# A change to a kernel

A Trainium2 kernel in raw Bass. Each change is traced through the code before it is run; then its result is given, and at the end why.

## The inputs

From the reference program:

~~~python
kernel_name = 'mk_recurrent_d1_jaxref_r8_9545c3'
~~~

The reference program's inputs, by name, type and shape:

~~~text
L0_attn_qkv: float32 [2, 1024, 256]
L0_attn_in_proj: float32 [768, 256]
L0_attn_in_proj_bias: float32 [768]
L0_attn_out_w: float32 [256, 256]
L0_attn_out_b: float32 [256]
L0_attn_alibi_slopes: float32 [16]
L0_ffn_w_norm: float32 [256]
L0_ffn_w_router: float32 [256, 32]
L0_ffn_w_gate: float32 [32, 256, 176]
L0_ffn_w_up: float32 [32, 256, 176]
L0_ffn_w_down: float32 [32, 176, 256]
L0_ffn_sw_gate: float32 [256, 704]
L0_ffn_sw_up: float32 [256, 704]
L0_ffn_sw_down: float32 [704, 256]
L0_ffn_w_shared_gate: float32 [256, 1]
~~~

## The kernel

This version passes the check below. Parts that the changes do not touch are left out, as marked.

~~~python
from contextlib import ExitStack
import concourse.bass as bass
from concourse import mybir
F32 = mybir.dt.float32
BF16 = mybir.dt.bfloat16
I32 = mybir.dt.int32
U32 = mybir.dt.uint32
ALU = mybir.AluOpType
ACT = mybir.ActivationFunctionType
AX_X = mybir.AxisListType.X
P = 128
B, S, D = 2, 1024, 256
T = B * S
NT = T // P
NQ = S // P
KC = D // P
H = 16
# ... lines 18 to 26 left out
LN_SLOPE = -0.6931471805599453 / (1 << 23)
LN_BASE = 0.6931471805599453 * (127 - 0.0430)
LN_EPS, RMS_EPS = 1e-5, 1e-6
UNITS = B * H
SLOTS = 4
SPLIT_ROWS = 6 * DH
SHIFT = SPLIT_ROWS
ROWS = SHIFT + 3 + 12
# ... lines 35 to 47 stand in the diff
    return s * (s + 1) // 2 * P
def build(nc, x, in_proj, in_b, out_w, out_b, slopes, w_norm, w_router, w_gate, w_up, w_down,
          sw_gate, sw_up, sw_down, w_sg, out):
    ctx = ExitStack()
    with ctx:
        def sb(name, shape, dt=F32):
            return ctx.enter_context(nc.sbuf_tensor(name, shape, dt))
        def sem(name):
            return ctx.enter_context(nc.semaphore(name))
# ... lines 57 to 60 left out
        slot_table = dram("slot_table", (CAP * E, 4), I32)
        q_parts = dram("q_parts", (3, B * D, S), BF16)
        k_parts = dram("k_parts", (3, B * D, S), BF16)
        q_alibi = dram("q_alibi", (UNITS, 15, S), BF16)
        k_alibi = dram("k_alibi", (UNITS, 15, S), BF16)
        att_rows = dram("att_rows", (B * D, S))
        XN = sb("XN", [P, NT, D])
        STACKS = sb("STACKS", [P, 2 * SLOTS, S], BF16)
# ... lines 69 to 74 left out
        VS = sb("VS", [P, UNITS, NQ * DH])
# ... lines 76 to 85 left out
        QS = [STACKS[:, r, :] for r in range(SLOTS)]
# ... lines 87 to 104 left out
        IDB = sb("IDB", [P, P], BF16)
# ... lines 106 to 141 left out
        DI = sb("DI", [P, TOPK, NT], I32)
        RWS = sb("RWS", [P, NT, TOPK, 4], I32)
        TI = sb("TI", [P, E, 4], I32)
        TABS = sb("TABS", [P, E * 4], I32)
        TS = sb("TS", [P, KC, NT])
        XS = sb("XS", [P, KC, B, NQ])
        XS2 = sb("XS2", [P, KC, B, NQ])
# ... lines 149 to 159 stand in the diff
        XET = sb("XET", [P, KC, P])
        IDX = sb("IDX", [P, SLOTS, 4], I32)
        RT = sb("RT", [P, BLK])
        HE = sb("HE", [FE, 2, CAP])
# ... lines 164 to 168 left out
        PSB = ctx.enter_context(nc.psum_tensor("PSB", [P, 8, 512], F32))
        psf = PSB[:, :, :].rearrange("p a n -> p (a n)")
# ... lines 171 to 207 left out
        stack_loaded = [sem(f"stack_loaded{r}") for r in range(SLOTS)]
        expert_loaded = [sem(f"expert_loaded{r}") for r in range(SLOTS)]
        p1_ready = sem("p1_ready")
        max_ready = sem("max_ready")
        exp1_done = sem("exp1_done")
        p2_ready = sem("p2_ready")
        exp2_done = sem("exp2_done")
# ... lines 215 to 219 left out
        seed_ready = sem("seed_ready")
        seed_exp = sem("seed_exp")
        c_chain = sem("c_chain")
        c_parts_ready = sem("c_parts_ready")
        c_rows_ready = sem("c_rows_ready")
        aux_ready = [sem(f"aux_ready{b}") for b in range(2)]
        shared_out = sem("shared_out")
        tanh_ready = sem("tanh_ready")
        silu_chain = sem("silu_chain")
        silu_done = sem("silu_done")
# ... lines 230 to 244 left out
        def bank(n):
            return PSB[:, n % 8, :]
        class Link:
            def __init__(self, eng, semaphore):
                self.eng, self.semaphore, self.n = eng, semaphore, 0
            def __call__(self, ins):
                self.n += 1
                ins.then_inc(self.semaphore, 1)
                self.eng.wait_ge(self.semaphore, self.n)
        def hold(eng, semaphore, count):
            eng.wait_ge(semaphore, count)
            eng.sem_inc(held, 1)
        def unit(it, k, per=1, add=0):
            return it * (SLOTS * per) + (per * k + add)
# ... lines 259 to 279 stand in the diff
                return ye_ready, unit(it, k, 1, 1)
            if task != GU and k % SLOTS == 3:
# ... lines 282 to 294 stand in the diff
            x_t = x.rearrange("b (t p) d -> p (b t) d", p=P)
            for g in range(4):
                sp.dma_start(XN[:, 4 * g:4 * g + 4, :], x_t[:, 4 * g:4 * g + 4, :]).then_inc(x_loaded[g], 16)
            sp.dma_start(INW, in_proj.rearrange("(a p) d -> p a d", p=P)).then_inc(w_loaded, 16)
# ... lines 299 to 318 left out
            for b in range(B):
                qa = q_alibi[b * H:(b + 1) * H, 3:15].rearrange("h (p r) s -> h p r s", r=4)
                ka = k_alibi[b * H:(b + 1) * H, 3:15].rearrange("h (p r) s -> h p r s", r=4)
                for dst, r, src in ((qa, 0, None), (qa, 2, None), (ka, 1, None), (ka, 3, None),
                                    (ka, 0, 0), (ka, 2, 1), (qa, 1, 2), (qa, 3, 3)):
                    source = SROW if src is None else \
# ... lines 325 to 348 left out
            def load_unit(u_head, u, slot):
                for dst, rows in ((QS, q_parts), (KS, k_parts)):
                    one = (rows[:, bass.ds(u_head, DH), :])
                    t = dst[slot]
                    if dst is QS:
# ... lines 354 to 356 left out
                    for r, part in plan:
                        sp.dma_start(t[r * DH:(r + 1) * DH, :], one[part]).then_inc(stack_loaded[slot], 16)
                sp.dma_start(QS[slot][SHIFT:ROWS, :], q_alibi[bass.ds(u, 1)].rearrange("a r s -> (a r) s"))\
                    .then_inc(stack_loaded[slot], 16)
                sp.dma_start(KS[slot][SHIFT:ROWS, :], k_alibi[bass.ds(u, 1)].rearrange("a r s -> (a r) s"))\
                    .then_inc(stack_loaded[slot], 16)
# ... lines 363 to 370 left out
            def phase(it, k):
                hold(sp, p2_ready, unit(it, k, NQ))
                bank_, before = aux(it, k - 1, DN)
                hold(sp, aux_ready[bank_], before + 1)
                load_unit(unit(it, k, DH, 3 * DH), unit(it, k, 1, 3), (k + 3) % SLOTS)
                store_heads(it, k - 1)
            def store_heads(it, k):
                hold(sp, o_evacuated, unit(it, k, 1, 1))
# ... lines 379 to 385 left out
            with sp.Fori(0, UNITS // SLOTS - 1) as it:
                for k in range(1, SLOTS + 1):
                    phase(it, k)
            for k in range(SLOTS):
                store_heads(UNITS // SLOTS - 1, k)
            for r in range(SLOTS):
                sp.wait_ge(o_stored[r], 64 * (UNITS // SLOTS + 1))
            sp.dma_start(ATTS, att_rows.rearrange("(b a p) t -> p b a t", b=B, p=P)).then_inc(fin_loaded, 16)
            sp.wait_ge(pv_done, UNITS * NQ)
            sp.dma_start(X, x_t).then_inc(fin_loaded, 16)
            sp.wait_ge(moe_added, 16 * UNITS)
# ... lines 397 to 403 left out
        def _(pe):
# ... lines 405 to 417 left out
            for base, src_t, ready in ((XN0, XN, xn_ready), (XF0, XF, xf_ready)):
                for g in range(8):
                    o = begin(base + g)
                    pe.wait_ge(ready, 2 * g + 2)
# ... lines 422 to 476 left out
                                  start=(a == 0), stop=False)
                    ins = pe.matmul(oo, BVR[:, DH * h:DH * h + 2 * DH], CNT[:, :, c:NQ - c:NQ - 1 - 2 * c],
                                    start=False, stop=True)
# ... lines 480 to 499 stand in the diff
                    c1 = min(c0 + 512, w)
                    pe.matmul(psf[:, base + c0:base + c1], q, KS[slot][0:ROWS, c0:c1],
# ... lines 502 to 514 stand in the diff
                key = KS[slot][0:ROWS, j * P:(j + 1) * P]
                for c0 in range(0, w, 512):
                    c1 = min(c0 + 512, w)
                    pe.matmul(psf[:, base + c0:base + c1], key, QS[slot][0:ROWS, j * P + c0:j * P + c1],
                              start=True, stop=(c0 > 0), skip_group_check=True)
                pe.matmul(psf[:, base:base + P], IDB[:, :], MK[:, :],
                          start=False, stop=True, skip_group_check=True).then_inc(p2_ready, 1)
            def values(it, k, s):
                j = step_tile(s)
                par = k % 2
# ... lines 525 to 528 left out
                probs = PB[:, par, prob_offset(s):prob_offset(s) + (s + 1) * P].rearrange("p (t q) -> p t q", q=P)
                for c in (3, 2, 1, 0):
# ... lines 531 to 533 left out
                    o = PSB[32 * c:32 * c + 32, O_BANK, 0:2 * P].rearrange("p (t q) -> p t q", q=P)
                    v = VH[:, par, j, :]
                    if c >= j:
                        ins = pe.matmul(o, v, probs[:, c - j:far - j + 1:far - c, :],
                                        start=False, stop=(j == 0), skip_group_check=True)
                    else:
                        ins = pe.matmul(o[:, 1, :], v, probs[:, far - j, :],
# ... lines 541 to 561 stand in the diff
                for c in range(KC):
                    ins = pe.transpose(o[:, c * P:(c + 1) * P], XE[:, k % 2, c * P:(c + 1) * P], IDF[:, :])
                ins.then_inc(ready, 1)
            def expert_up(it, k, o, ready):
                slot = k % SLOTS
                pe.wait_ge(expert_loaded[slot], turn(it, k, SLOTS, 48, 48))
# ... lines 568 to 574 left out
                ins.then_inc(ready, 1)
            def expert_down(it, k, o, ready):
                slot = k % SLOTS
                pe.wait_ge(silu_done, silu(it, k, GU) + 1)
                for f in range(2):
                    ins = pe.matmul(o[:, 0:D], HE[:, f, :], WD[slot][:, f, :], start=(f == 0), stop=(f == 1))
                ins.then_inc(ready, 1)
            def shared(it, k, task, part, last):
                slot, which = k % SLOTS, 0 if task == SA else 1
                b, _ = aux(it, k, aux_index(task, last))
                o, ready = PSB[:, AUX + b, :], aux_ready[b]
                if part == 0:
                    aux_begin(it, k, task, last)
                if slot < 3:
                    ch = 2 * slot + which
                    m = FSZ[ch]
                    if ch == 0 and part == 0:
                        pe.wait_ge(block_ready, turn(it, k, SLOTS, 1, 1))
# ... lines 593 to 596 left out
                else:
                    if which == 0 and part == 0:
                        pe.wait_ge(silu_done, silu(it, k, GU))
                    for ch in range(3 * part, 3 * part + 3):
                        m = FSZ[ch]
                        ins = pe.matmul(o[:, 0:D], HS[0:m, ch, which * P:(which + 1) * P], SWD[0:m, ch, :],
# ... lines 603 to 637 stand in the diff
            expert_down(UNITS // SLOTS - 1, SLOTS - 1, *aux_begin(UNITS // SLOTS - 1, SLOTS - 1, DN, True))
            pe.wait_ge(fin_loaded, 48)
            pe.wait_ge(o_evacuated, UNITS)
            pe.wait_ge(exp2_done, UNITS * NQ)
            for g in range(NT // 2):
                for a in range(2):
                    t = 2 * g + a
                    b, tb = t // NQ, t % NQ
                    for c in range(KC):
                        ins = pe.matmul(PSB[:, g, a * D:(a + 1) * D], ATTS[:, b, c, tb * P:(tb + 1) * P],
# ... lines 648 to 650 left out
        def _(act):
            def task(n):
# ... lines 653 to 658 left out
            for m in range(3):
                n = W0 + m
                evacuate(n, WIT[:, :, 2 * m * P:(2 * m + 2) * P].rearrange("p c (a m) -> p a c m", a=2),
                         task(n).rearrange("p (a c m) -> p a c m", a=2, c=KC))
            evacuate(W0 + 3, OWT[:, :, :].rearrange("p c (a m) -> p a c m", a=2),
                     task(W0 + 3).rearrange("p (a c m) -> p a c m", a=2, c=KC))
# ... lines 665 to 673 left out
            for base, dst in ((XN0, XNT), (XF0, XFT)):
                for g in range(8):
                    n = base + g
                    evacuate(n, dst[:, :, 2 * g * P:(2 * g + 2) * P].rearrange("p c (a m) -> p a c m", a=2),
                             task(n).rearrange("p (a c m) -> p a c m", a=2, c=KC))
            for g in range(2):
                n = R0 + g
                evacuate(n, LG[:, 8 * g:8 * g + 8, :],
                         task(n).rearrange("p (t e) -> p t e", e=64)[:, :, 0:E + 1])
            def qk(b):
                for j in range(8):
                    n, i, m = (QK0 if b == 0 else QK1) + j, 8 * b + j, j % 4
                    o = task(n)
# ... lines 687 to 691 left out
            act.activation(LE[:, :, :], LS0[:, :, :], ACT.Exp).then_inc(router_exp, 1)
            act.activation(W4E[:, :, :], W4[:, :, :], ACT.Exp).then_inc(router_exp, 1)
            act.activation(SGE[:, :], LG[:, :, E], ACT.Tanh, scale=0.5).then_inc(router_exp, 1)
            qk(0)
            qk(1)
            o = task(U0)
            act.activation(UL[:, :, :].rearrange("p (b h) s -> p h b s", b=B),
# ... lines 699 to 708 stand in the diff
                base = P2_BANK[s] * 512
                if s == 0 and k >= 1:
                    act.wait_ge(pv_done, unit(it, k, NQ, 1 - NQ))
# ... lines 712 to 721 stand in the diff
                return PSB[:, AUX + b, :]
            def tanh_gate(it, k, a, task_, rows):
                z = silu_index(k, task_)
                o = aux_task(it, k, a)
                if z >= 2:
                    act.wait_ge(silu_done, silu(it, k, task_) - 1)
                act.activation(ET[0:rows, z % 2, :], o[0:rows, 0:BLK], ACT.Tanh, scale=0.5)\
                    .then_inc(tanh_ready, 1)
            def shared(it, k, a, task_):
                which = 0 if task_ == SA else 1
# ... lines 732 to 734 left out
                else:
                    o = aux_task(it, k, a)
                    t = turn(it, k, SLOTS, 2, which)
# ... lines 738 to 747 stand in the diff
                if k >= 1:
                    act.wait_ge(ye_free, unit(it, k))
# ... lines 750 to 777 stand in the diff
                act.wait_ge(fin_z, g + 1)
                e = XFT[:, :, :].rearrange("p c n -> p (c n)")[:, 512 * g:512 * (g + 1)]
                act.activation(e, XN[:, 2 * g:2 * g + 2, :].rearrange("p a d -> p (a d)"), ACT.Tanh, scale=0.5).then_inc(fin_e, 1)
        @block.vector
        def _(dve):
            link = Link(dve, dve_self)
            def root(stats, n):
                dve.wait_ge(sqrt_ready, n)
                link(dve.reciprocal(stats[:, 2, :], stats[:, 1, :]))
                link(dve.tensor_tensor(stats[:, 3, :], stats[:, 2, :], stats[:, 2, :], ALU.mult))
                link(dve.tensor_tensor(stats[:, 4, :], stats[:, 3, :], stats[:, 0, :], ALU.mult))
                link(dve.tensor_scalar(stats[:, 3, :], stats[:, 4, :], -0.5, 1.5, ALU.mult, ALU.add))
                link(dve.tensor_tensor(stats[:, 5, :], stats[:, 3, :], stats[:, 2, :], ALU.mult))
# ... lines 791 to 803 left out
            dve.tensor_scalar(NRM[:, 0, :], MV[:, :, 1], LN_EPS, None, ALU.add).then_inc(stat_ready, 1)
# ... lines 805 to 807 left out
            link(dve.tensor_tensor(SLR[:, 0:1], SL[:, :], SLB[:, 0:1], ALU.subtract))
            link(dve.tensor_copy(SLB[:, 1:2], SLR[:, 0:1]))
            link(dve.tensor_tensor(SLR[:, 1:2], SLR[:, 0:1], SLB[:, 1:2], ALU.subtract))
            link(dve.tensor_copy(SLB[:, 2:3], SLR[:, 1:2]))
            link(dve.tensor_copy(SLP[:, :], SLB[:, :]))
            for p in range(3):
                ins = dve.tensor_scalar(SROW[:, p, :], ONER, SLP[:, p:p + 1], None, ALU.mult)
# ... lines 815 to 818 left out
            for t in range(NT):
                dve.tensor_scalar(XN[:, t, :], XN[:, t, :], MV[:, t, 0:1], NRM[:, 5, t:t + 1],
                                  ALU.subtract, ALU.mult).then_inc(xn_ready, 1)
            dve.wait_ge(row_loaded, 80)
            link(dve.tensor_scalar(BQS[:, 0:2], BQK[:, 0:2], SCALE, None, ALU.mult))
            link(dve.tensor_copy(BQS[:, 2:4], BQK[:, 2:4]))
            dve.wait_ge(ss_ready, NT)
            dve.tensor_scalar(NR2[:, 0, :], SS[:, :], 1.0 / D, RMS_EPS, ALU.mult, ALU.add).then_inc(stat_ready, 1)
# ... lines 827 to 829 left out
            for t in range(NT):
                dve.scalar_tensor_tensor(out=XF[:, t, :], in0=XN[:, t, :], scalar=NR2[:, 5, t:t + 1],
                                         in1=WN[:, :], op0=ALU.mult, op1=ALU.mult).then_inc(xf_ready, 1)
# ... lines 833 to 838 left out
            link(dve.tensor_tensor(LS0[:, :, :], LG[:, :, 0:E], V8[:, :, 0:1].broadcast_to([P, NT, E]), ALU.subtract))
            link(dve.tensor_tensor(W4[:, :, :], V8[:, :, 0:TOPK], V8[:, :, 0:1].broadcast_to([P, NT, TOPK]),
                                   ALU.subtract))
# ... lines 842 to 856 left out
            link(dve.tensor_tensor(PROD[:, :, 0:2, :], OH[:, :, 0:2, :], OH[:, :, 2:4, :], ALU.add))
            link(dve.tensor_tensor(MB[:, :, :], PROD[:, :, 0, :], PROD[:, :, 1, :], ALU.add))
            link(dve.memset(MC[:, 0, :], 0.0))
            for t in range(1, NT):
                ins = dve.tensor_tensor(MC[:, t, :], MC[:, t - 1, :], MB[:, t - 1, :], ALU.add)
# ... lines 862 to 864 left out
            def qk_split(b):
                for j in range(8):
# ... lines 867 to 872 left out
                    link(dve.tensor_tensor(QV[r], QV[r], SPL[r][:, 0, :], ALU.subtract))
                    link(dve.tensor_copy(SPL[r][:, 1, :], QV[r]))
                    dve.tensor_tensor(SPL[r][:, 2, :], QV[r], SPL[r][:, 1, :], ALU.subtract).then_inc(split_ready, 1)
            dve.wait_ge(router_exp, 3)
            link(dve.tensor_reduce(ZS[:, :], LE[:, :, :], AX_X, ALU.add))
            link(dve.reciprocal(ZR[:, :], ZS[:, :]))
            dve.wait_ge(token_ids, 3)
            link(dve.tensor_tensor(RWS[:, :, :, 1].bitcast(F32), W4E[:, :, :],
                                   ZR[:, :].unsqueeze(2).broadcast_to([P, NT, TOPK]), ALU.mult))
            link(dve.tensor_scalar(SG[:, :], SGE[:, :], 0.5, 0.5, ALU.mult, ALU.add))
            pos = bank(POS0).rearrange("p (t e) -> p t e", e=E)
            dve.wait_ge(pro_ready[POS0 % 8], POS0 // 8 + 1)
            dve.tensor_tensor(PROD, OH, pos.unsqueeze(2).broadcast_to([P, NT, TOPK, E]), ALU.mult)\
                .then_inc(pro_free[POS0 % 8], 1)
            dve.wait_ge(pro_free[POS0 % 8], POS0 // 8 + 1)
            link(dve.tensor_reduce(PK[:, :, :], PROD, AX_X, ALU.add))
            link(dve.tensor_scalar(BAD[:, :, :], PK[:, :, :], float(CAP), float(CAP * E), ALU.is_ge, ALU.mult))
            link(dve.scalar_tensor_tensor(out=DST[:, :, :], in0=PK[:, :, :], scalar=float(E), in1=IDXF[:, :, :],
                                          op0=ALU.mult, op1=ALU.add))
            link(dve.tensor_tensor(DST2[:, :, :], DST[:, :, :], BAD[:, :, :], ALU.add))
# ... lines 893 to 896 left out
            link(dve.tensor_reduce(TS[:, :, :], XNT[:, :, :].rearrange("p c (t q) -> p c t q", q=P), AX_X, ALU.add))
            ts = TS[:, :, :].rearrange("p c (b t) -> p c b t", b=B)
            link(dve.memset(XS[:, :, :, NQ - 1], 0.0))
            for t in reversed(range(NQ - 1)):
                link(dve.tensor_tensor(XS[:, :, :, t], XS[:, :, :, t + 1], ts[:, :, :, t + 1], ALU.add))
            dve.tensor_scalar(XS2[:, :, :, :], XS[:, :, :, :], FLOOR, None, ALU.mult).then_inc(tsum_ready, 1)
            qk_split(1)
            dve.wait_ge(alibi_stored, 16 * 10 * B)
            for g in range(8):
                n = V0 + g
                dve.wait_ge(pro_ready[n % 8], n // 8 + 1)
                for a in range(2):
                    t = 2 * g + a
                    b = t // NQ
                    ins = dve.tensor_tensor(VS[:, b * H:(b + 1) * H, DH * (t % NQ):DH * (t % NQ + 1)],
                                            bank(n)[:, a * D:(a + 1) * D].rearrange("p (h d) -> p h d", d=DH),
                                            BV[:, :].rearrange("p (h d) -> p h d", d=DH), ALU.add)
                    if a == 0:
# ... lines 915 to 937 stand in the diff
                n = silu(it, k, task_)
                psum = PSB[0:rows, AUX + b, :]
                dve.wait_ge(tanh_ready, n + 1)
                dve.scalar_tensor_tensor(out=RT[0:rows, :], in0=ET[0:rows, z % 2, :], scalar=1.0,
                                         in1=psum[:, 0:BLK], op0=ALU.add, op1=ALU.mult).then_inc(silu_chain, 1)
                dve.wait_ge(silu_chain, n + 1)
                dve.scalar_tensor_tensor(out=dst, in0=RT[0:rows, :], scalar=0.5, in1=psum[:, BLK:2 * BLK],
                                         op0=ALU.mult, op1=ALU.mult).then_inc(silu_done, 1)
            def shared(it, k, a, task_):
# ... lines 947 to 949 left out
                ch = 2 * slot + (0 if task_ == SA else 1)
                if ch == 0 and k >= SLOTS:
                    b, before = aux(it, k - 1, SB)
                    dve.wait_ge(aux_ready[b], before + 1)
                silu_up(it, k, a, task_, HS[0:FSZ[ch], ch, :], FSZ[ch])
            def evacuate_heads(it, k):
                slot = k % SLOTS
                dve.wait_ge(pv_done, unit(it, k, NQ, NQ))
                dve.wait_ge(o_stored[slot], turn(it, k, SLOTS, 64, 64))
                u = unit(it, k)
# ... lines 960 to 994 stand in the diff
            evacuate_heads(UNITS // SLOTS - 1, SLOTS - 1)
            dve.wait_ge(fin_loaded, 48)
            dve.wait_ge(ye_ready, UNITS)
# ... lines 998 to 1003 left out
            for g in range(NT // 2):
                c = slice(512 * g, 512 * (g + 1))
                dve.tensor_tensor(zf[:, c], zf[:, c], shf[:, c], ALU.add).then_inc(fin_z, 1)
            for g in range(NT // 2):
# ... lines 1008 to 1010 left out
                fin(dve.scalar_tensor_tensor(out=zf[:, c], in0=ef[:, c], scalar=1.0, in1=zf[:, c],
                                             op0=ALU.add, op1=ALU.mult))
                fin(dve.tensor_tensor(vf[:, 0:512].rearrange("p (a d) -> p a d", a=2),
                                      PSB[:, g, :].rearrange("p (a d) -> p a d", a=2),
                                      OB[:, :].unsqueeze(1).broadcast_to([P, 2, D]), ALU.add))
                fin(dve.scalar_tensor_tensor(out=vf[:, 512:1024], in0=vf[:, 0:512], scalar=0.5, in1=zf[:, c],
                                             op0=ALU.mult, op1=ALU.mult))
                dve.tensor_tensor(xall[:, c], xall[:, c], vf[:, 512:1024], ALU.add).then_inc(fin_out, 1)
                dve.wait_ge(fin_out, g + 1)
        @block.gpsimd
        def _(pool):
            link = Link(pool, pool_self)
            link(pool.memset(IDF[:, :], 0.0))
            link(pool.memset(IDB[:, :], 0.0))
# ... lines 1025 to 1031 left out
            pool.affine_select(out=IDB[:, :], in_=IDB[:, :], compare_op=ALU.not_equal, fill=1.0, base=0,
# ... lines 1033 to 1050 left out
            pool.tensor_scalar(CNT[:, :, :], CNT[:, :, :], FLOOR, None, ALU.mult).then_inc(const_ready, 1)
            pool.memset(VH[:, :, :, :], 0.0).then_inc(const_ready, 1)
            link(pool.memset(TI[:, :, :], 0))
            pool.iota(TI[:, :, 2], [[0, E]], base=T, channel_multiplier=1).then_inc(table_tile, 1)
            link(pool.memset(RWS[:, :, :, 3], 0))
# ... lines 1056 to 1095 stand in the diff
                for kk in range(TOPK):
                    pool.indirect_dma_start(
                        out=slot_table, out_offset=bass.IndirectOffsetOnAxis(ap=DI[:, kk, t:t + 1], axis=0),
                        in_=RWS[:, t, kk, :], in_offset=None, bounds_check=CAP * E - 1, oob_is_err=False)\
# ... lines 1100 to 1107 stand in the diff
            for n in range(V0, V0 + 8):
                pool.wait_ge(pro_free[n % 8], n // 8 + 1)
            def sbuf_cols(tile, start, n):
                return tile[:, start:start + n] if isinstance(start, int) else tile[:, bass.ds(start, n)]
            def prepare(it, k):
                slot, par = k % SLOTS, k % 2
                if k >= 2:
                    hold(pool, pv_done, unit(it, k, NQ, -NQ))
                vflat = VS[:, :, :].rearrange("p u n -> p (u n)")
                pool.tensor_copy(VH[:, par, :, 0:DH],
                                 sbuf_cols(vflat, unit(it, k, NQ * DH), NQ * DH)
                                 .rearrange("p (t d) -> p t d", d=DH)).then_inc(v_ready, 1)
                pool.tensor_copy(IDX[:, slot, :], sbuf_cols(TABS, unit(it, k, 4), 4)).then_inc(idx_ready, 1)
                hold(pool, idx_ready, unit(it, k, 1, 1))
                if k >= 2:
                    hold(pool, xet_ready, unit(it, k, 1, -1))
                pool.indirect_dma_start(
                    out=XE[:, par, :], out_offset=None, in_=xf_rows,
                    in_offset=bass.IndirectOffsetOnAxis(ap=IDX[:, slot, 0:1].bitcast(U32), axis=0),
                    bounds_check=T - 1, oob_is_err=False).then_inc(xe_loaded[par], 16)
            def copy_block(it, k):
                c0 = turn(it, k, SLOTS, BLK)
                src = XFT[:, :, c0:c0 + BLK] if isinstance(c0, int) else XFT[:, :, bass.ds(c0, BLK)]
                pool.tensor_copy(XFB[:, :, :], src).then_inc(block_ready, 1)
            def copy_scales(it, k):
                if k >= SLOTS:
                    hold(pool, *aux_done(it, k - 1, SB))
                pool.tensor_copy(SGB[:, :], sbuf_cols(SG, turn(it, k, SLOTS, 2), 2)).then_inc(scale_ready, 1)
            def scatter(it, k):
                slot, par = k % SLOTS, k % 2
                hold(pool, ye_ready, unit(it, k, 1, 1))
                if k >= 1:
                    hold(pool, moe_added, unit(it, k, 16))
                pool.sem_inc(ye_free, 1)
                pool.indirect_dma_start(
                    out=moe_rows, out_offset=bass.IndirectOffsetOnAxis(ap=IDX[:, slot, 2:3].bitcast(U32), axis=0),
                    in_=YE[:, par, :], in_offset=None, bounds_check=T + CAP - 1, oob_is_err=True,
                    compute_op=ALU.add).then_inc(moe_added, 16)
# ... lines 1146 to 1164 stand in the diff
        'L0_attn_alibi_slopes', 'L0_ffn_w_norm', 'L0_ffn_w_router', 'L0_ffn_w_gate', 'L0_ffn_w_up',
        'L0_ffn_w_down', 'L0_ffn_sw_gate', 'L0_ffn_sw_up', 'L0_ffn_sw_down', 'L0_ffn_w_shared_gate']
def kernel(**inputs):
    import numpy as _np
# ... lines 1169 to 1181 left out
~~~

## The check

Each version is built for the chip and then run in the instruction-level simulator with its race detector on. The run must end, and the outputs must be finite and agree with the reference within bounds. A version can fail by a data race, a semaphore race, a deadlock, NaN or inf, wrong values, a read of memory that it has not written, or a refusal by the build. The simulator fills memory that was never written with NaN and refuses most reads of bytes that still belong to an earlier tile. The race detector takes semaphore waits and drains, with what follows from them, as order. Queue order serves between TensorE's matmuls and transposes, except in the row-tile case below; on another engine it does not order a compute instruction's write after an earlier compute instruction's read, whatever the distance. It also counts as data races, when nothing orders them, two engines on one PSUM bank and 32-partition quadrant, reads included; two matmuls from different row tiles of one tiling mode into one bank and quadrant; and two Pool instructions in which different Q7 cores both read or both write the same 16 partitions, the cores being counted from each operand's start partition. A wait on an engine's compute instruction covers its earlier compute instructions. Most reads of SBUF or PSUM bytes last written under another tensor's name are refused, padding included.

## Change 1, to the kernel above

~~~diff
--- before.py
+++ after.py
@@ -35,13 +35,13 @@
 BLK = 256
 O_BANK, AUX = 5, 6
 PAD = 16
-TR, SA, CB, GU, SB, CA, DN = range(7)
-AUX_TASKS = 7
+TR, SA, C, GU, SB, DN = range(6)
+AUX_TASKS = 6
 W0, XN0, XF0, R0, QK0, POS0, QK1, V0, U0 = 0, 4, 12, 20, 22, 30, 31, 39, 47
 PRO_TASKS = 48
 def step_tile(s):
     return NQ - 1 - s
-AHEAD = NQ + NQ // 2
+AHEAD = 2 * NQ
 P1_BANK = [0, 2, 0, 2, 0, 1, 0, 2]
 P2_BANK = [4, 4, 4, 4, 3, 3, 3, 3]
 def prob_offset(s):
@@ -149,11 +149,11 @@
         UL = sb("UL", [P, UNITS, 2])
         NEGM = sb("NEGM", [P, 2, NQ])
         LSUM = sb("LSUM", [P, 2, NQ])
-        LNS = sb("LNS", [P, 2, 4])
-        LEX = sb("LEX", [P, 2, 4])
-        CC = sb("CC", [P, 2, 4])
-        CR = sb("CR", [P, 2, 2, 4])
-        C3 = sb("C3", [P, 2, 4, 3], BF16)
+        LNS = sb("LNS", [P, NQ])
+        LEX = sb("LEX", [P, NQ])
+        CC = sb("CC", [P, NQ])
+        CR = sb("CR", [P, 2, NQ])
+        C3 = sb("C3", [P, NQ, 3], BF16)
         VH = sb("VH", [P, 2, NQ, 2 * DH])
         OEV = sb("OEV", [P, SLOTS, 2, P])
         XE = sb("XE", [P, 2, D])
@@ -259,21 +259,17 @@
         def turn(it, k, n, per=1, add=0):
             return it * (SLOTS // n * per) + (per * (k // n) + add)
         def aux(it, k, a):
-            n = 2 + AUX_TASKS * k + a
+            n = 1 + AUX_TASKS * k + a
             return n % 2, it * (SLOTS * AUX_TASKS // 2) + n // 2
         def aux_index(task, last):
-            return task - (task > CB) - (task > CA) if last else task
+            return task - (task > C) if last else task
         def silu_index(k, task):
             return 10 * (k // SLOTS) + 3 * (k % SLOTS) + (0 if k % SLOTS == 3 else {SA: 0, GU: 1, SB: 2}[task])
         def silu(it, k, task):
             return it * 10 + silu_index(k, task)
-        def ahead_unit(n):
-            return (n + NQ // 2) // NQ - 2
         def aux_done(it, k, task):
-            if task == CB:
-                return c_rows_ready, unit(it, k, 2, 3)
-            if task == CA:
-                return c_rows_ready, unit(it, k, 2, 4)
+            if task == C:
+                return c_rows_ready, unit(it, k, 1, 2)
             if task == TR:
                 return xet_ready, unit(it, k, 1, 1)
             if task == DN:
@@ -282,13 +278,15 @@
                 return shared_out, turn(it, k, SLOTS, 2, 1 if task == SA else 2)
             return silu_done, silu(it, k, task) + 1
         def phases(eng, phase):
-            phase(0, 0, True, NQ)
-            phase(0, 1, False, NQ)
+            phase(0, 0, True, True)
+            phase(0, 1, False, True)
             with eng.Fori(0, UNITS // SLOTS - 1) as it:
                 for k in range(2, SLOTS + 2):
-                    phase(it, k, False, NQ)
-            phase(UNITS // SLOTS - 1, 2, False, NQ // 2)
-            phase(UNITS // SLOTS - 1, 3, False, 0)
+                    phase(it, k, False, True)
+            phase(UNITS // SLOTS - 1, 2, False, False)
+            phase(UNITS // SLOTS - 1, 3, False, False)
+        def is_last(it, k):
+            return isinstance(it, int) and unit(it, k) == UNITS - 1
         block = ctx.enter_context(nc.Block())
         @block.sync
         def _(sp):
@@ -480,20 +478,17 @@
             ins.then_inc(pro_ready[U0 % 8], 1)
             for b in range(8):
                 pe.wait_ge(pro_free[b], PRO_TASKS // 8)
-            def pass1(it, k, s, n=None):
+            def pass1(it, k, s):
                 i = step_tile(s)
-                du = 1 if s < NQ // 2 else 2
-                if n is not None:
-                    k = ahead_unit(n)
-                slot = (k + du) % SLOTS
+                slot = k % SLOTS
                 base = P1_BANK[s] * 512
-                if s == NQ // 2:
-                    pe.wait_ge(stack_loaded[slot], turn(it, k + 2, SLOTS, 14 * 16, 14 * 16))
+                if s == 0:
+                    pe.wait_ge(stack_loaded[slot], turn(it, k, SLOTS, 14 * 16, 14 * 16))
                 used = {0: -1, 1: 0, 2: 1, 3: 2, 4: 3, 5: 3, 6: 5, 7: 4}[s]
-                if n is None or unit(0, k, NQ, AHEAD + used) > 0:
-                    pe.wait_ge(exp1_done, unit(it, k, NQ, AHEAD + used))
-                if n is None and s == 1:
-                    pe.wait_ge(exp2_done, unit(it, k, NQ))
+                if k > 0 or used > 0:
+                    pe.wait_ge(exp1_done, unit(it, k, NQ, used))
+                if k >= 2 and s == 1:
+                    pe.wait_ge(exp2_done, unit(it, k, NQ, -2 * NQ))
                 w = P * (i + 1)
                 q = QS[slot][0:ROWS, i * P:(i + 1) * P]
                 for c0 in range(0, w, 512):
@@ -502,13 +497,13 @@
                               start=True, stop=(c1 < w), skip_group_check=True)
                 pe.matmul(psf[:, base + i * P:base + w], IDB[:, :], MQ[:, :],
                           start=False, stop=True, skip_group_check=True).then_inc(p1_ready, 1)
-            def pass2(it, k, s, last):
+            def pass2(it, k, s, ahead):
                 j = step_tile(s)
                 slot = k % SLOTS
                 base = P2_BANK[s] * 512
                 if s == 0:
-                    pe.wait_ge(c_rows_ready, unit(it, k, 2, 2))
-                if s == 4 and not last:
+                    pe.wait_ge(c_rows_ready, unit(it, k, 1, 1))
+                if s == 4 and ahead:
                     pe.wait_ge(exp1_done, unit(it, k, NQ, AHEAD + 4))
                 pe.wait_ge(exp2_done, unit(it, k, NQ, s))
                 w = P * (NQ - j)
@@ -541,21 +536,21 @@
                                         start=(far == j), stop=False, skip_group_check=True)
                 ins.then_inc(pv_done, 1)
             def aux_begin(it, k, task, last=False):
-                order = [t for t in range(AUX_TASKS) if not (last and t in (CB, CA))]
+                order = [t for t in range(AUX_TASKS) if not (last and t == C)]
                 a = order.index(task)
                 if a >= 2:
                     pe.wait_ge(*aux_done(it, k, order[a - 2]))
                 elif k >= 1:
-                    pe.wait_ge(*aux_done(it, k - 1, CA if a == 0 else DN))
-                else:
-                    pe.wait_ge(c_rows_ready, a + 1)
+                    pe.wait_ge(*aux_done(it, k - 1, SB if a == 0 else DN))
+                elif a == 1:
+                    pe.wait_ge(c_rows_ready, 1)
                 b, _ = aux(it, k, a)
                 return PSB[:, AUX + b, :], aux_ready[b]
-            def c_transpose(o, ready, half, parts_count):
+            def c_transpose(o, ready, parts_count):
                 pe.wait_ge(c_parts_ready, parts_count)
-                for i in range(4):
+                for i in range(NQ):
                     ins = pe.transpose(o[SHIFT:SHIFT + 3, i * P // 2:(i + 1) * P // 2].bitcast(BF16),
-                                       C3[:, half, i, :], IDB[:, :])
+                                       C3[:, i, :], IDB[:, :])
                 ins.then_inc(ready, 1)
             def expert_transpose(it, k, o, ready):
                 pe.wait_ge(xe_loaded[k % 2], turn(it, k, 2, 16, 16))
@@ -603,35 +598,33 @@
                                         start=(ch == 0), stop=(ch == NF - 1))
                 if part:
                     ins.then_inc(ready, 1)
-            for n in range(AHEAD):
-                pass1(0, None, (n + NQ // 2) % NQ, n)
-            for half in range(2):
-                c_transpose(PSB[:, AUX + half, :], aux_ready[half], half, half + 1)
+            for u in range(2):
+                for s in range(NQ):
+                    pass1(0, u, s)
+            c_transpose(PSB[:, AUX, :], aux_ready[0], 1)
             pe.wait_ge(sw_loaded, 64)
             def phase(it, k, first, ahead):
-                last = ahead == 0
+                last = is_last(it, k)
                 for s in range(NQ):
-                    if s < ahead:
-                        pass1(it, k, s)
-                    pass2(it, k, s, last)
+                    if ahead:
+                        pass1(it, k + 2, s)
+                    pass2(it, k, s, ahead)
                     if s >= 2:
                         values(it, k, s - 2)
                     elif not first:
                         values(it, k - 1, s + 6)
-                    if s == 0:
-                        if not first:
-                            expert_down(it, k - 1, *aux_begin(it, k - 1, DN))
+                    if s == 0 and not first:
+                        expert_down(it, k - 1, *aux_begin(it, k - 1, DN))
+                    if s == 1:
                         expert_transpose(it, k, *aux_begin(it, k, TR))
                     if s in (1, 2):
                         shared(it, k, SA, s - 1, last)
                     if s == 3 and not last:
-                        c_transpose(*aux_begin(it, k, CB), 0, unit(it, k, 2, 3))
+                        c_transpose(*aux_begin(it, k, C), unit(it, k, 1, 2))
                     if s == 4:
                         expert_up(it, k, *aux_begin(it, k, GU, last))
                     if s in (5, 6):
                         shared(it, k, SB, s - 5, last)
-                    if s == 6 and not last:
-                        c_transpose(*aux_begin(it, k, CA), 1, unit(it, k, 2, 4))
             phases(pe, phase)
             values(UNITS // SLOTS - 1, SLOTS - 1, 6)
             values(UNITS // SLOTS - 1, SLOTS - 1, 7)
@@ -699,10 +692,12 @@
                            o[:, 0:4 * H].rearrange("p (h b s) -> p h b s", h=H, b=B), ACT.Copy)\
                 .then_inc(pro_free[U0 % 8], 1)
             def exp1(it, k, s):
-                i, par = step_tile(s), (k + 1 + (s >= NQ // 2)) % 2
+                i, par = step_tile(s), k % 2
                 base = P1_BANK[s] * 512
                 sc = psf[:, base:base + (i + 1) * P]
-                act.wait_ge(max_ready, unit(it, k, NQ, AHEAD + s + 1))
+                act.wait_ge(max_ready, unit(it, k, NQ, s + 1))
+                if s == 0 and k >= 2:
+                    act.wait_ge(c_parts_ready, unit(it, k, 1, -1))
                 act.activation(sc, sc, ACT.Exp, bias=NEGM[:, par, i:i + 1],
                                accum_out=LSUM[:, par, i:i + 1]).then_inc(exp1_done, 1)
             def exp2(it, k, s):
@@ -712,10 +707,9 @@
                 act.wait_ge(p2_ready, unit(it, k, NQ, s + 1))
                 act.activation(PB[:, k % 2, prob_offset(s):prob_offset(s) + (s + 1) * P],
                                psf[:, base:base + (s + 1) * P], ACT.Exp).then_inc(exp2_done, 1)
-            def exp_seed(it, k, half):
-                n = unit(it, k, 2, half)
-                act.wait_ge(seed_ready, n + 1)
-                act.activation(LEX[:, half, :], LNS[:, half, :], ACT.Exp).then_inc(seed_exp, 1)
+            def exp_seed(it, k):
+                act.wait_ge(seed_ready, unit(it, k, 1, 1))
+                act.activation(LEX[:, :], LNS[:, :], ACT.Exp).then_inc(seed_exp, 1)
             def aux_task(it, k, a):
                 b, before = aux(it, k, a)
                 act.wait_ge(aux_ready[b], before + 1)
@@ -738,10 +732,11 @@
                     act.wait_ge(scale_ready, turn(it, k, SLOTS, 1, 1))
                     dst = SH[:, t, :] if isinstance(t, int) else SH[:, bass.ds(t, 1), :].rearrange("p o d -> p (o d)")
                     act.activation(dst, o[:, 0:D], ACT.Copy, scale=SGB[:, which:which + 1]).then_inc(shared_out, 1)
-            for n in range(AHEAD):
-                exp1(0, ahead_unit(n), (n + NQ // 2) % NQ)
-                if n in (5, 9):
-                    exp_seed(0, 0, n // 8)
+            for u in range(2):
+                for s in range(NQ):
+                    exp1(0, u, s)
+                    if u == 1 and s == 1:
+                        exp_seed(0, 0)
             def weigh(it, k, last):
                 o = aux_task(it, k, aux_index(DN, last))
                 act.wait_ge(idx_ready, unit(it, k, 1, 1))
@@ -750,28 +745,26 @@
                 act.activation(YE[:, k % 2, :], o[:, 0:D], ACT.Copy,
                                scale=IDX[:, k % SLOTS, 1:2].bitcast(F32)).then_inc(ye_ready, 1)
             def phase(it, k, first, ahead):
-                last = ahead == 0
+                last = is_last(it, k)
                 ix = lambda t: aux_index(t, last)
                 for s in range(NQ):
                     exp2(it, k, s)
                     if s == 0 and not first:
                         weigh(it, k - 1, False)
                     if s == 1:
+                        if not last:
+                            exp_seed(it, k + 1)
                         o = aux_task(it, k, ix(TR))
                         act.activation(XET[:, :, :].rearrange("p c m -> p (c m)"), o[:, 0:D], ACT.Copy)\
                             .then_inc(xet_ready, 1)
-                        if not last:
-                            exp_seed(it, k + 1, 0)
-                    if s == 4 and not last:
-                        exp_seed(it, k + 1, 1)
                     if s == 3:
                         shared(it, k, ix(SA), SA)
                     if s == 5:
                         tanh_gate(it, k, ix(GU), GU, FE)
                     if s == 7:
                         shared(it, k, ix(SB), SB)
-                    if s < ahead:
-                        exp1(it, k, s)
+                    if ahead:
+                        exp1(it, k + 2, s)
             phases(act, phase)
             weigh(UNITS // SLOTS - 1, SLOTS - 1, True)
             for g in range(NT // 2):
@@ -915,23 +908,21 @@
                         link(ins)
                 ins.then_inc(pro_free[n % 8], 1)
             def row_max(it, k, s):
-                i, par = step_tile(s), (k + 1 + (s >= NQ // 2)) % 2
+                i, par = step_tile(s), k % 2
                 base = P1_BANK[s] * 512
-                dve.wait_ge(p1_ready, unit(it, k, NQ, AHEAD + s + 1))
+                dve.wait_ge(p1_ready, unit(it, k, NQ, s + 1))
+                if s == 0 and k >= 2:
+                    dve.wait_ge(c_parts_ready, unit(it, k, 1, -1))
                 dve.tensor_reduce(NEGM[:, par, i:i + 1], psf[:, base:base + (i + 1) * P], AX_X, ALU.max,
                                   negate=True).then_inc(max_ready, 1)
             def clamp(it, k, s):
                 dve.wait_ge(exp2_done, unit(it, k, NQ, s + 1))
                 p = PB[:, k % 2, prob_offset(s):prob_offset(s) + (s + 1) * P]
                 dve.tensor_scalar(p, p, FLOOR, None, ALU.max).then_inc(clamp_done, 1)
-            def c_rows(semaphore, count, b, half, slot):
-                c0 = 512 * half
-                dve.wait_ge(semaphore, count)
-                dve.tensor_copy(QS[slot][SHIFT:SHIFT + 3, c0:c0 + 512],
-                                PSB[SHIFT:SHIFT + 3, AUX + b, 0:256].bitcast(BF16)).then_inc(c_rows_ready, 1)
-            def next_c_rows(it, k, task):
-                b, before = aux(it, k, task)
-                c_rows(aux_ready[b], before + 1, b, 0 if task == CB else 1, (k + 1) % SLOTS)
+            def c_rows(it, k, b, count):
+                dve.wait_ge(aux_ready[b], count)
+                dve.tensor_copy(QS[k % SLOTS][SHIFT:SHIFT + 3, :], PSB[SHIFT:SHIFT + 3, AUX + b, :].bitcast(BF16))\
+                    .then_inc(c_rows_ready, 1)
             def silu_up(it, k, a, task_, dst, rows):
                 b, _ = aux(it, k, a)
                 z = silu_index(k, task_)
@@ -960,35 +951,34 @@
                 ul = UL[:, u, :] if isinstance(u, int) else UL[:, bass.ds(u, 1), :].rearrange("p o s -> p (o s)")
                 dve.tensor_tensor(OEV[:, slot, :, :], PSB[:, O_BANK, 0:2 * P].rearrange("p (t q) -> p t q", q=P),
                                   ul.unsqueeze(2).broadcast_to([P, 2, P]), ALU.add).then_inc(o_evacuated, 1)
-            for n in range(AHEAD):
-                row_max(0, ahead_unit(n), (n + NQ // 2) % NQ)
-            for half in range(2):
-                c_rows(aux_ready[half], 1, half, half, 0)
+            for u in range(2):
+                for s in range(NQ):
+                    row_max(0, u, s)
+            c_rows(0, 0, 0, 1)
             dve.wait_ge(pro_free[U0 % 8], U0 // 8 + 1)
             def phase(it, k, first, ahead):
-                last = ahead == 0
+                last = is_last(it, k)
                 ix = lambda t: aux_index(t, last)
                 for s in range(NQ):
                     if s > 0:
                         clamp(it, k, s - 1)
                     elif not first:
                         clamp(it, k - 1, NQ - 1)
-                    if s < ahead:
-                        row_max(it, k, s)
+                    if ahead:
+                        row_max(it, k + 2, s)
                     if s == 1 and not first:
                         evacuate_heads(it, k - 1)
                     if s == 3:
                         shared(it, k, ix(SA), SA)
                     if s == 4 and not last:
-                        next_c_rows(it, k, CB)
+                        b, before = aux(it, k, C)
+                        c_rows(it, k + 1, b, before + 1)
                     if s == 5:
                         if not first:
                             b, before = aux(it, k - 1, DN)
                             dve.wait_ge(aux_ready[b], before + 1)
                         silu_up(it, k, ix(GU), GU, HE[:, :, :].rearrange("p f c -> p (f c)"), FE)
                     if s == 7:
-                        if not last:
-                            next_c_rows(it, k, CA)
                         shared(it, k, ix(SB), SB)
             phases(dve, phase)
             clamp(UNITS // SLOTS - 1, SLOTS - 1, NQ - 1)
@@ -1056,40 +1046,40 @@
             pool.iota(RWS[:, :, :, 0], [[P, NT], [0, TOPK]], base=0, channel_multiplier=1).then_inc(token_ids, 1)
             pool.iota(RWS[:, :, :, 2], [[P, NT], [0, TOPK]], base=0, channel_multiplier=1).then_inc(token_ids, 1)
             pool.memset(RWS[:, :, :, 1], 0).then_inc(token_ids, 1)
-            def chain(it, k, half):
-                par, i0 = k % 2, 4 * half
-                n = unit(it, k, 2, half)
-                lsum, cc = LSUM[:, par, i0:i0 + 4], CC[:, half, :]
-                t, a = CR[:, half, 0, :], CR[:, half, 1, :]
-                hold(pool, exp1_done, unit(it, k, NQ, 4 * half + 4))
-                pool.tensor_scalar(LNS[:, half, :], lsum.bitcast(I32), LN_SLOPE, LN_BASE, ALU.mult, ALU.add)\
+            def chain(it, k):
+                par = k % 2
+                n = unit(it, k)
+                lsum, cc = LSUM[:, par, :], CC[:, :]
+                t, a = CR[:, 0, :], CR[:, 1, :]
+                hold(pool, exp1_done, unit(it, k, NQ, NQ))
+                pool.tensor_scalar(LNS[:, :], lsum.bitcast(I32), LN_SLOPE, LN_BASE, ALU.mult, ALU.add)\
                     .then_inc(seed_ready, 1)
                 hold(pool, seed_ready, n + 1)
                 if not (isinstance(it, int) and unit(it, k) == 0):
-                    hold(pool, c_rows_ready, n - 1)
-                pool.tensor_tensor(cc, NEGM[:, par, i0:i0 + 4], LNS[:, half, :], ALU.add).then_inc(c_chain, 1)
+                    hold(pool, c_rows_ready, n)
+                pool.tensor_tensor(cc, NEGM[:, par, :], LNS[:, :], ALU.add).then_inc(c_chain, 1)
                 hold(pool, seed_exp, n + 1)
-                pool.tensor_tensor(t, lsum, LEX[:, half, :], ALU.mult).then_inc(c_chain, 1)
-                hold(pool, c_chain, n * 11 + 2)
+                pool.tensor_tensor(t, lsum, LEX[:, :], ALU.mult).then_inc(c_chain, 1)
+                hold(pool, c_chain, unit(it, k, 11, 2))
                 pool.tensor_scalar(t, t, -1.0, None, ALU.add).then_inc(c_chain, 1)
-                hold(pool, c_chain, n * 11 + 3)
+                hold(pool, c_chain, unit(it, k, 11, 3))
                 pool.tensor_scalar(a, t, -1 / 3, 0.5, ALU.mult, ALU.add).then_inc(c_chain, 1)
-                hold(pool, c_chain, n * 11 + 4)
+                hold(pool, c_chain, unit(it, k, 11, 4))
                 pool.tensor_tensor(a, a, t, ALU.mult).then_inc(c_chain, 1)
-                hold(pool, c_chain, n * 11 + 5)
+                hold(pool, c_chain, unit(it, k, 11, 5))
                 pool.tensor_scalar(a, a, -1.0, None, ALU.add).then_inc(c_chain, 1)
-                hold(pool, c_chain, n * 11 + 6)
+                hold(pool, c_chain, unit(it, k, 11, 6))
                 pool.tensor_tensor(a, a, t, ALU.mult).then_inc(c_chain, 1)
-                hold(pool, c_chain, n * 11 + 7)
+                hold(pool, c_chain, unit(it, k, 11, 7))
                 pool.tensor_tensor(cc, cc, a, ALU.add).then_inc(c_chain, 1)
-                hold(pool, c_chain, n * 11 + 8)
-                pool.tensor_copy(C3[:, half, :, 0], cc).then_inc(c_chain, 1)
-                hold(pool, c_chain, n * 11 + 9)
-                pool.tensor_tensor(t, cc, C3[:, half, :, 0], ALU.subtract).then_inc(c_chain, 1)
-                hold(pool, c_chain, n * 11 + 10)
-                pool.tensor_copy(C3[:, half, :, 1], t).then_inc(c_chain, 1)
-                hold(pool, c_chain, n * 11 + 11)
-                pool.tensor_tensor(C3[:, half, :, 2], t, C3[:, half, :, 1], ALU.subtract).then_inc(c_parts_ready, 1)
+                hold(pool, c_chain, unit(it, k, 11, 8))
+                pool.tensor_copy(C3[:, :, 0], cc).then_inc(c_chain, 1)
+                hold(pool, c_chain, unit(it, k, 11, 9))
+                pool.tensor_tensor(t, cc, C3[:, :, 0], ALU.subtract).then_inc(c_chain, 1)
+                hold(pool, c_chain, unit(it, k, 11, 10))
+                pool.tensor_copy(C3[:, :, 1], t).then_inc(c_chain, 1)
+                hold(pool, c_chain, unit(it, k, 11, 11))
+                pool.tensor_tensor(C3[:, :, 2], t, C3[:, :, 1], ALU.subtract).then_inc(c_parts_ready, 1)
             pool.wait_ge(dest_ready, 1)
             pool.wait_ge(table_cleared, 16)
             for t in range(NT):
@@ -1100,8 +1090,7 @@
                         .then_inc(scattered, 16)
             pool.wait_ge(scattered, 16 * NT * TOPK)
             pool.dma_start(TABS[:, :], slot_table.rearrange("(c e) w -> c (e w)", e=E)).then_inc(table_loaded, 16)
-            chain(0, 0, 0)
-            chain(0, 0, 1)
+            chain(0, 0)
             pool.wait_ge(table_loaded, 16)
             pool.wait_ge(xf_stored, 16)
             pool.wait_ge(moe_started, 32)
@@ -1146,19 +1135,19 @@
             prepare(0, 0)
             copy_block(0, 0)
             def phase(it, k, first, ahead):
-                if ahead:
-                    chain(it, k + 1, 0)
-                    prepare(it, k + 1)
+                last = is_last(it, k)
+                if not last:
+                    chain(it, k + 1)
                 if not first:
                     scatter(it, k - 1)
+                if not last:
+                    prepare(it, k + 1)
                 if k % SLOTS == 0:
                     copy_scales(it, k)
-                if k % SLOTS == SLOTS - 1 and ahead:
+                if k % SLOTS == SLOTS - 1 and not last:
                     b, before = aux(it, k - 1, SB)
                     hold(pool, aux_ready[b], before + 1)
                     copy_block(it, k + 1)
-                if ahead:
-                    chain(it, k + 1, 1)
             phases(pool, phase)
             scatter(UNITS // SLOTS - 1, SLOTS - 1)
 _INS = ['L0_attn_qkv', 'L0_attn_in_proj', 'L0_attn_in_proj_bias', 'L0_attn_out_w', 'L0_attn_out_b',
~~~

### Trace

**Step 1. The hunks, in order.**
- Constants: CB and CA become one task C; AUX_TASKS goes 7 to 6; AHEAD goes 12 to 16.
- Buffers: LNS, LEX, CC, CR and C3 lose the half axis and hold 8 columns.
- Helpers: `aux` has offset 1; `aux_index`, `aux_done` and `phases` are rewritten; `is_last` is new.
- PE: `pass1` takes its own unit k; `pass2` takes `ahead`; `aux_begin` and `c_transpose` work on the whole unit; DN stays at s=0, TR moves to s=1, C sits at s=3.
- ACT: `exp1` par is k%2, with a c_parts_ready wait; one `exp_seed` at s=1.
- DVE: `row_max` likewise; one `c_rows` of 1024 columns at s=4.
- Pool: one `chain` per unit, then scatter, then prepare.

**Step 2. Trip counts.** Phases are units 0 and 1, then it 0..6 with k 2..5 (units 2..29), then 30 and 31. The prologue runs pass1 for units 0 and 1, giving 16 counts. Phases 0..29 have `ahead` true and add 30*8=240, so p1_ready, max_ready and exp1_done all end at 256 = 32*8. `is_last` is true only at (7,3); unit 30 still makes C for unit 31. The counts agree.

**Step 3. Does pass1 share a bank with a live tile?** Banks by s: 0-1, 2-3, 0-1, 2-3, 0, 1, 0, 2. The wait is `exp1_done, unit(it, k, NQ, used)`.
- s=0 waits 8k-1, which is s≤6 of the unit before, the last users of banks 0 and 1.
- s=1 waits 8k, which covers s=7 on bank 2. Bank 3 was last used by pass2 s=4..7 of the preceding phase. For phase p the unit is p+2, and `unit(it, k, NQ, -2 * NQ)` gives 8p, all exp2 of earlier phases.
- s=2..7 wait counts 1,2,3,3,5,4, each past the last user of its bank.

pass2 s=4 enters bank 3 after `AHEAD + 4` = 8p+20, which is exp1 of unit p+2 through s=3. Phases 30 and 31 have no pass1 and skip that wait. PSUM pairs are ordered.

**Step 4. Are the stacks present in time?** The first pass1 of a unit is now s=0, and the wait moved there: `stack_loaded[slot], turn(it, k, SLOTS, 14 * 16, 14 * 16)`. Unit 2 gives slot 2, 224; unit 7 at it=0 gives slot 3, 448. SP phase k loads unit k+3 (unit 4 at k=1) after DN(k-1), which PE issues in phase k at s=0; the user is PE phase k+1. The loads of units 0..3 lie in left-out lines that the diff does not alter.

**Step 5. Can c_rows overwrite rows that pass1 still reads?** c_rows(k+1) writes QS rows 96:99 in DVE phase k at s=4, after aux_ready of C. PE ran pass1(k+1) in phase k-1, before that transpose, and PE had waited for the stack's DMAs. A wait on an engine's compute instruction covers its earlier compute instructions. Unit 0's copy follows the whole prologue. The reload of the slot waits p2_ready, and pass2 had waited `c_rows_ready, unit(it, k, 1, 1)`. Closed.

**Step 6. Aux banks.** n=1+6k+a. The prologue C is n=0 on bank 0. Unit 0: TR 1, SA 2, C 3, GU 4, SB 5, DN 6; unit 1 TR is 7. Task n-2 of TR is SB(k-1), and of SA is DN(k-1), exactly `SB if a == 0 else DN`. At k=0, SA waits c_rows_ready 1; TR on the other bank has only prologue users, and those end at pro_free. SB waits C: `unit(it, k, 1, 2)`, the copies of units 0..k+1. For unit 31 the list is TR 187, SA 188, GU 189, SB 190, DN 191, contiguous, and `aux_index(DN, True)` is 4. SP's DN(k-1) wait is n=6k, bank 0, count 3k+1, the matching increment. Emission order on PE follows n.

**Step 7. The transpose shapes.** Eight outputs of 64 words fill 512 words, one bank, at partitions 96:99. The Trainium skill's PSUM page says a 2-byte transpose writes pairs in whole words; each run of 128 starts 4-byte aligned, so elements land in place. DVE reads 1024 bf16 from PSUM (reads of any dtype are allowed) into 1024 SBUF columns. Legal.

**Step 8. Do single buffers race between chains?** Chain(k+1) writes LNS. Its readers were exp_seed(k), covered by `hold(pool, seed_exp, n + 1)`, and the cc add, covered by c_chain 11k+2. LEX is rewritten after seed_ready, and Pool has by then held c_chain for its read. CC's last read is increment 10, held. CR t and C3 are read by the last instruction, which increments only c_parts_ready. Is that held before t is rewritten? Chain(k+1) holds c_rows_ready ≥ k+1, so c_rows(k) has run, which followed c_transpose(k), which waited c_parts_ready ≥ k+1. That also frees C3. Each chain increments c_chain 11 times, matching `unit(it, k, 11, ...)`.

**Step 9. LSUM and NEGM parity.** Unit k+2 reuses unit k's column in phase k. Both row_max and exp1 wait at s=0 for c_parts_ready ≥ (k+2)-1 = k+1, so chain(k) is finished, and chain(k) had held exp1_done 8(k+1). At k=2 the wait is 1. Neither reuse can overtake its readers.

**Step 10. Can the earlier order deadlock?** ACT phase k s=1 waits seed_ready k+2 from chain(k+1), at the head of Pool phase k. That chain needs exp1_done 8(k+2), finished in ACT phase k-1, and c_rows(k), DVE phase k-1 s=4. Pool phase k-1 must end first: scatter(k-2) needs weigh(k-2), ACT phase k-1 s=0; prepare(k) needs pv_done 8(k-1), PE phase k-1 s=1. All lie earlier. PE s=3 needs c_parts k+2, which needs exp_seed at ACT s=1; ACT s=0's exp1 needs only chain(k). PE s=4 GU needs DVE s=3; SB at s=5 needs DVE s=4; DVE s=4 needs PE s=3. weigh(k-1) needs ye_free from scatter(k-2), Pool phase k-1.

In the prologue exp_seed(0,0) follows exp1(1,1); chain(0) needs exp1_done 8 only, and the table work printed before it needs DVE work issued before row_max. No cycle.

**Step 11. Scatter before prepare.** prepare(k+1) rewrites IDX slot (k-3)%4; scatter(k-1) has held moe_added 16(k-1), so scatter(k-3) landed. XE's reader TR(k-1) is held by `xet_ready, unit(it, k, 1, -1)`. VH's readers are held by pv_done 8k. Nothing is left loose.

**Step 12. Weighing.** No wait was lost with the removed halves, the values are the same arithmetic over eight columns, and SBUF does not grow. The riskiest new access is the single-buffered t and C3, closed by `hold(pool, c_rows_ready, n)`; next is the parity reuse of NEGM and LSUM, closed by the c_parts_ready waits. The forecast is a pass, with remaining doubt in the left-out lines.

Verdict before the run: it passes the check (chance of passing: 89 in 100).

### Result

The version failed with a data race.

~~~text
RaceCondition: Single-core race (core 0)
WRITE(RT) without proper synchronization with prior op READ(RT) which is DVE instruction #960, but this WRITE is only synchronized with DVE instructions through #959.
Prior Instruction I-4062 : DVE TensorScalarPtr wait:S[silu_chain]>=78 out=[dt.float32@HE_set:[[256, 88], [1, 256]]] in=[dt.float32@RT_set:[[256, 88], [1, 256]], 0.5, dt.float32@PSB_set+3328:[[4096, 88], [1, 256]]] op0=AluOpType.mult reverse0=False op1=AluOpType.mult reverse1=False apply_transpose=False is_tensor_scalar_addr=False is_scalar_tensor_tensor=True is_tensor_tensor_scan=False negate_second_output=False  update:S[silu_done]++1
Current Instruction I-4068 : DVE TensorScalarPtr wait:S[tanh_ready]>=79 out=[dt.float32@RT_set:[[256, 64], [1, 256]]] in=[dt.float32@ET_set:[[512, 64], [1, 256]], 1, dt.float32@PSB_set+3584:[[4096, 64], [1, 256]]] op0=AluOpType.add reverse0=False op1=AluOpType.mult reverse1=False apply_transpose=False is_tensor_scalar_addr=False is_scalar_tensor_tensor=True is_tensor_tensor_scan=False negate_second_output=False  update:S[silu_chain]++1
~~~

## Trying a fix

No step traced RT. The message has the DVE write of RT for silu task 78 (tanh_ready 79, SB of unit 30) unordered after the read by task 77 (silu_chain 78, GU of unit 30). The ACT wait `silu(it, k, task_) - 1` is 77 and covers only tasks 0 to 76. Before the change, `next_c_rows(it, k, CA)` stood before SB; PE issued CA after `silu_done` of GU. With CA gone, phases 0 to 29 are ordered only by `max_ready` of row_max at s=6, which exp1 waits for before the SB tanh. Phase 30 has `ahead` false, and SB in `aux_begin` waits for C. The removed CA call set it off. With RT kept a single buffer, a repair must order each RT write after the read of task n-1. A `silu_done` wait inside `silu_up` does so for every task at the single place where RT is written.

~~~diff
--- before.py
+++ after.py
@@ -929,4 +929,5 @@
                 n = silu(it, k, task_)
                 psum = PSB[0:rows, AUX + b, :]
+                dve.wait_ge(silu_done, n)
                 dve.wait_ge(tanh_ready, n + 1)
                 dve.scalar_tensor_tensor(out=RT[0:rows, :], in0=ET[0:rows, z % 2, :], scalar=1.0,
~~~

Task n then waits for silu_done n, the completion of the last RT reader, task n-1; for the failing write that is 78. DVE issued that instruction earlier and the n+1st increment follows the wait, so neither a deadlock nor a semaphore race arises. A count of 0 for the first task already occurs in pass2. The remaining risk is another order that the removed halves or the absent row_max supplied in units 30 and 31, perhaps in left-out lines. Chance of passing: 86 in 100.

The patched version passed the check.

The run confirms the missing order on RT: with the one wait added, the whole check passes. It does not show what a chip does, on which the patched version was not run. The patch cures the fault. The earlier RT read was already covered in the other phases, and the change stays whole. "The single place where RT is written" holds for the printed lines; beyond them it is a guess at left-out lines.

## Why change 1 failed

The rule that decides is the check's: outside TensorE, queue order does not order a compute instruction's write after an earlier compute instruction's read, whatever the distance. The two instructions need a wait or a drain, direct or through other engines, that covers the read itself.

The Trainium skill's TensorE page calls VectorE's queue strict FIFO, and its VectorE page reports measured stale reads after writes with no semaphore between. With two clamps between read and write here, harm on a chip is doubtful, yet unsettled.

The trace in hindsight. No step took up RT, so the fault lay in a place not visited. Step 8 asked about reused buffers for the Pool chains only, and step 6 checked aux banks, not the DVE scratch behind them.

Step 12's "No wait was lost with the removed halves" is false. Step 6 listed the new order TR, SA, C, GU, SB, DN; in the old one CA sat two places after GU, so its `aux_begin` waited for GU's `silu_done`. Removing CA moved that wait to DN, after SB.

Step 2 gave `ahead` to phases 0 to 29 alone, and step 3 said that phases 30 and 31 have no pass1, but used this only for PSUM. Listing the waits before the write to `RT[0:rows, :]` in unit 30 would have shown that none covers GU's read. Unit 31 has a cover: PE waits for `silu_done` 79 in its SA before GU. The patched version puts the wait in `silu_up` itself, where it no longer depends on which aux tasks or work-ahead a phase has.

To carry over. When a pipeline task is removed or its lead changed, recheck each reused scratch buffer on every engine, in all phases and above all in the tail phases, where work-ahead stops. For each reuse, name the wait that covers the previous read, since here it ran through an unrelated task.
